# A change to a kernel

A Trainium2 kernel in Tile for eight cores. Each change is traced through the code before it is run; then its result is given, and at the end why.

## The inputs

From the reference program:

~~~python
kernel_name = 'mk_xattn_ffn_d1_seqx_r8_0e5efb'
~~~

The reference program's inputs, by name, type and shape, before any split over the cores:

~~~text
x: bfloat16 [16, 128, 256]
ctx_2048: bfloat16 [16, 128, 256]
mask_Bx1x2048_fk1: bfloat16 [16, 1, 256]
L0_xattn_Wq: bfloat16 [128, 128]
L0_xattn_bq: bfloat16 [128]
L0_xattn_Wk: bfloat16 [128, 128]
L0_xattn_bk: bfloat16 [128]
L0_xattn_Wv: bfloat16 [128, 128]
L0_xattn_bv: bfloat16 [128]
L0_ffn_w_norm: bfloat16 [256]
L0_ffn_w_gv: bfloat16 [2048, 256]
L0_ffn_w_out: bfloat16 [256, 1024]
~~~

## The kernel

This version passes the check below.

~~~python
import math
import concourse.bass as bass
import concourse.tile as tile
from concourse import mybir
BF = mybir.dt.bfloat16
F16 = mybir.dt.float16
F32 = mybir.dt.float32
ALU = mybir.AluOpType
ACTF = mybir.ActivationFunctionType
AX = mybir.AxisListType
CORES = ("core_a", "core_b", "hbm")
ALL = [list(range(8))]
EPS = 1e-5
MAGIC = 1536.0
ISQ = 1.0 / math.sqrt(8.0)
def input_shard_spec():
    return {
        "x": (CORES, None, None),
        "ctx_2048": (CORES, None, None),
        "mask_Bx1x2048_fk1": (CORES, None, None),
        "L0_ffn_w_gv": (CORES, None),
        "L0_ffn_w_out": (None, CORES),
    }
def kernel(tc, ins, outs):
    nc = tc.nc
    out = outs[0]
    from concourse.masks import make_identity
    with (
        tc.sbuf_pool(name="const", bufs=1) as cp,
        tc.sbuf_pool(name="work", bufs=2) as wp,
        tc.sbuf_pool(name="exps", bufs=6) as ep,
        tc.psum_pool(name="pbig", bufs=2) as pb,
        tc.psum_pool(name="pmm", bufs=4) as pm,
    ):
        x_sb = cp.tile([128, 2, 256], BF, name="x_sb")
        c_sb = cp.tile([128, 2, 256], BF, name="c_sb")
        wq = cp.tile([128, 128], BF, name="wq")
        wk = cp.tile([128, 128], BF, name="wk")
        wv = cp.tile([128, 128], BF, name="wv")
        bq = cp.tile([128, 1], BF, name="bq")
        bk = cp.tile([128, 1], BF, name="bk")
        bv = cp.tile([128, 128], BF, name="bv")
        ms = cp.tile([128, 2, 2], BF, name="ms")
        wn = cp.tile([128, 256], BF, name="wn")
        wgv = cp.tile([128, 2, 256], BF, name="wgv")
        wo = cp.tile([128, 2, 128], BF, name="wo")
        nc.sync.dma_start(out=x_sb[:], in_=ins["x"][:, :, :].rearrange("b c t -> c b t"))
        nc.scalar.dma_start(out=c_sb[:], in_=ins["ctx_2048"][:, :, :].rearrange("b c t -> c b t"))
        nc.sync.dma_start(out=wk[:], in_=ins["L0_xattn_Wk"][:, :])
        nc.scalar.dma_start(out=wq[:], in_=ins["L0_xattn_Wq"][:, :])
        nc.sync.dma_start(out=wv[:], in_=ins["L0_xattn_Wv"][:, :])
        nc.sync.dma_start(out=bq[:], in_=ins["L0_xattn_bq"][:].rearrange("(p o) -> p o", o=1))
        nc.sync.dma_start(out=bk[:], in_=ins["L0_xattn_bk"][:].rearrange("(p o) -> p o", o=1))
        nc.sync.dma_start(out=ms[:], in_=ins["mask_Bx1x2048_fk1"][:, 0, :].rearrange("b (k p) -> p b k", p=128))
        nc.gpsimd.dma_start(out=wgv[:], in_=ins["L0_ffn_w_gv"][:, :].rearrange("(k p) d -> p k d", p=128))
        nc.gpsimd.dma_start(out=wo[:], in_=ins["L0_ffn_w_out"][:, :].rearrange("(k p) h -> p k h", p=128))
        nc.sync.dma_start(out=bv[:], in_=ins["L0_xattn_bv"][:].partition_broadcast(128))
        nc.sync.dma_start(out=wn[:], in_=ins["L0_ffn_w_norm"][:].partition_broadcast(128))
        ident = cp.tile([128, 128], BF, name="ident")
        make_identity(nc, ident[:])
        ident16 = cp.tile([128, 128], F16, name="ident16")
        nc.vector.tensor_copy(ident16[:], ident[:])
        ones = cp.tile([128, 128], F32, name="ones")
        nc.vector.memset(ones[:], 1.0)
        mjf = cp.tile([128, 4], F32, name="mjf")
        nc.vector.reduce_sum(
            mjf[:], ident[:].rearrange("p (g j d) -> p j g d", g=4, j=4), axis=AX.XY
        )
        pw = cp.tile([128, 4], F32, name="pw")
        nc.vector.memset(pw[:], -0.5)
        nc.vector.memset(pw[:, 1:2], 0.5)
        wT = cp.tile([128, 3, 128], BF, name="wT")
        pt = pm.tile([128, 3, 128], BF, name="pt", tag="mm")
        for i, w in enumerate((wk, wq, wv)):
            nc.tensor.transpose(pt[:, i, :], w[:], ident[:])
        nc.scalar.copy(wT[:], pt[:])
        wkT, wqT, wvT = wT[:, 0, :], wT[:, 1, :], wT[:, 2, :]
        st = cp.tile([128, 2, 6], F32, name="st")
        mv = cp.tile([128, 2, 2], F32, name="mv")
        for b in range(2):
            nc.vector.bn_stats(st[:, b, :], x_sb[:, b, :])
            nc.vector.bn_aggr(mv[:, b, :], st[:, b, :])
        vps = cp.tile([128, 2], F32, name="vps")
        nc.vector.tensor_scalar(vps[:], mv[:, :, 1], EPS, None, ALU.add)
        rst = cp.tile([128, 2], F32, name="rst")
        nc.gpsimd.tensor_tensor(rst[:], vps[:], pw[:, 2:4], ALU.pow)
        xn = cp.tile([128, 2, 256], F16, name="xn")
        for b in range(2):
            nc.vector.tensor_scalar(xn[:, b, :], x_sb[:, b, :], mv[:, b, 0:1], rst[:, b : b + 1], ALU.subtract, ALU.mult)
        k_sb = cp.tile([128, 2, 256], F16, name="k_sb")
        q_sb = cp.tile([128, 2, 256], F16, name="q_sb")
        qm = cp.tile([128, 2, 4, 256], F16, name="qm")
        v_sb = cp.tile([128, 2, 2, 16, 9], F16, name="v_sb")
        pk = pm.tile([128, 2, 256], F32, name="pk", tag="mm")
        nc.tensor.matmul(pk[:], wkT, c_sb[:], start=True, stop=True)
        bk32 = cp.tile([128, 1], F32, name="bk32")
        nc.gpsimd.tensor_copy(bk32[:], bk[:])
        nc.scalar.activation(k_sb[:], pk[:], ACTF.Identity, bias=bk32[:], scale=1.0)
        pv = pm.tile([128, 2, 2, 128], F32, name="pv", tag="mm")
        for b in range(2):
            for k in range(2):
                nc.tensor.matmul(pv[:, b, k, :], c_sb[:, b, k * 128 : k * 128 + 128], wvT, start=True, stop=True)
        vt = cp.tile([128, 2, 2, 128], F32, name="vt")
        for b in range(2):
            nc.vector.tensor_tensor(vt[:, b], pv[:, b], bv[:].unsqueeze(1).broadcast_to([128, 2, 128]), ALU.add)
        ms32 = cp.tile([128, 2, 2], F32, name="ms32")
        nc.gpsimd.tensor_copy(ms32[:], ms[:])
        for b in range(2):
            for k in range(2):
                nc.vector.tensor_scalar(
                    v_sb[:, b, k, :, 0:8], vt[:, b, k, :].rearrange("p (h d) -> p h d", h=16),
                    ms32[:, b, k : k + 1], None, ALU.mult)
        nc.gpsimd.tensor_copy(v_sb[:, :, :, :, 8], ms32[:].unsqueeze(3).broadcast_to([128, 2, 2, 16]))
        pq = pm.tile([128, 2, 256], F32, name="pq", tag="mm")
        nc.tensor.matmul(pq[:], wqT, xn[:], start=True, stop=True)
        for b in range(2):
            nc.vector.tensor_scalar(q_sb[:, b, :], pq[:, b, :], bq[:], None, ALU.add)
            for j in range(4):
                nc.vector.tensor_scalar(qm[:, b, j, :], q_sb[:, b, :], mjf[:, j : j + 1], None, ALU.mult)
        wsum = cp.tile([128, 2], F32, name="wsum")
        nc.vector.tensor_reduce(wsum[:, 0:1], wgv[:].rearrange("p a b -> p (a b)"), axis=AX.X, op=ALU.add, apply_absolute_value=True)
        nc.vector.tensor_reduce(wsum[:, 1:2], wo[:].rearrange("p a b -> p (a b)"), axis=AX.X, op=ALU.add, apply_absolute_value=True)
        wsall = cp.tile([128, 8, 2], F32, name="wsall")
        with tc.collective(replica_groups=ALL, shared_outs=[wsall[:]], sems=1) as cc:
            (recv,) = cc.sems
            n = cc.remote_dma_broadcast_einops(wsall[:], wsum[:], remote_sem=recv, repeat="R p f -> S p R f")
            cc.wait_inc(recv, n, acquire=[wsall[:]])
        pw6 = pm.tile([128, 6, 128], BF, name="pw6", tag="mm")
        for d in range(2):
            for k in range(2):
                nc.tensor.transpose(pw6[:, 2 * d + k, :], wgv[:, k, d * 128 : d * 128 + 128], ident[:])
        for k in range(2):
            nc.tensor.transpose(pw6[:, 4 + k, :], wo[:, k, :], ident[:])
        wraw = cp.tile([128, 768], BF, name="wraw")
        nc.vector.tensor_copy(wraw[:], pw6[:].rearrange("p a b -> p (a b)"))
        psum_ws = pm.tile([128, 16], F32, name="psum_ws", tag="mm")
        nc.tensor.matmul(psum_ws[:], ones[:], wsall[:].rearrange("p r f -> p (r f)"), start=True, stop=True)
        tot = cp.tile([128, 2], F32, name="tot")
        nc.vector.reduce_sum(tot[:], psum_ws[:].rearrange("p (r f) -> p f r", f=2), axis=AX.X)
        mw = cp.tile([128, 2], F32, name="mw")
        nc.vector.tensor_scalar(mw[:, 0:1], tot[:, 0:1], 1.0 / (2048 * 256), EPS, ALU.mult, ALU.max)
        nc.vector.tensor_scalar(mw[:, 1:2], tot[:, 1:2], 1.0 / (1024 * 256), EPS, ALU.mult, ALU.max)
        thr = cp.tile([128, 2], F32, name="thr")
        nthr = cp.tile([128, 2], F32, name="nthr")
        nc.vector.tensor_scalar(thr[:], mw[:], 0.5, None, ALU.mult)
        nc.vector.tensor_scalar(nthr[:], mw[:], -0.5, None, ALU.mult)
        wneg = cp.tile([128, 768], BF, name="wneg")
        wqt = cp.tile([128, 768], BF, name="wqt")
        for i, (lo, hi) in enumerate(((0, 512), (512, 768))):
            nc.vector.tensor_scalar(wneg[:, lo:hi], wraw[:, lo:hi], nthr[:, i : i + 1], -1.0, ALU.is_lt, ALU.mult)
            nc.vector.scalar_tensor_tensor(wqt[:, lo:hi], wraw[:, lo:hi], thr[:, i : i + 1], wneg[:, lo:hi], ALU.is_gt, ALU.add)
        wall = cp.tile([128, 8, 768], BF, name="wall")
        with tc.collective(replica_groups=ALL, shared_outs=[wall[:]], sems=1) as cc:
            (recv,) = cc.sems
            n = cc.remote_dma_broadcast_einops(wall[:], wqt[:], remote_sem=recv, repeat="R p f -> S p R f")
            cc.wait_inc(recv, n, acquire=[wall[:]])
        o_all = [cp.tile([128, 8, 256], BF, name=f"o_all{b}") for b in range(2)]
        def attention(b):
            po = pm.tile([128, 2, 16, 9], F32, name="po", tag="mm")
            for jp in range(2):
                for gp in range(2):
                    es = []
                    for k in range(2):
                        ps = pb.tile([128, 2, 2, 256], F32, name="ps", tag="big")
                        for gi in range(2):
                            r = 32 * (2 * gp + gi)
                            nc.tensor.matmul(
                                ps[:, gi], k_sb[r : r + 32, b, k * 128 : k * 128 + 128],
                                qm[r : r + 32, b, 2 * jp : 2 * jp + 2, :], start=True, stop=True,
                                tile_position=(r, 0))
                        e = ep.tile([128, 2, 2, 256], BF, name="e", tag="e")
                        nc.scalar.activation(e[:], ps[:], ACTF.Exp, scale=ISQ)
                        es.append(e)
                    for gi in range(2):
                        for ji in range(2):
                            h = 4 * (2 * gp + gi) + 2 * jp + ji
                            for t in range(2):
                                for k in range(2):
                                    nc.tensor.matmul(
                                        po[:, t, h, :], es[k][:, gi, ji, t * 128 : t * 128 + 128],
                                        v_sb[:, b, k, h, :], start=(k == 0), stop=(k == 1))
            den = wp.tile([128, 2, 16], F32, name="den")
            nc.vector.tensor_scalar(den[:], po[:, :, :, 8], 1e-30, None, ALU.max)
            rden = wp.tile([128, 2, 16], F32, name="rden")
            nc.vector.reciprocal(rden[:], den[:])
            at = wp.tile([128, 2, 128], F16, name="at")
            for t in range(2):
                nc.vector.scalar_tensor_tensor(
                    at[:, t, :].rearrange("p (h d) -> p h d", h=16), po[:, t, :, 0:8], ms32[:, b, t : t + 1],
                    rden[:, t, :].unsqueeze(2).broadcast_to([128, 16, 8]), ALU.mult, ALU.mult)
            pa = pm.tile([128, 2, 128], F16, name="pa", tag="mm")
            for t in range(2):
                nc.tensor.transpose(pa[:, t, :], at[:, t, :], ident16[:])
            x1 = wp.tile([128, 256], F32, name="x1")
            nc.vector.tensor_tensor(x1[:], pa[:].rearrange("p a b -> p (a b)"), x_sb[:, b, :], ALU.add)
            return x1
        def ffn(b, x1):
            st2 = wp.tile([128, 6], F32, name="st2")
            mv2 = wp.tile([128, 2], F32, name="mv2")
            nc.vector.bn_stats(st2[:], x1[:])
            nc.vector.bn_aggr(mv2[:], st2[:])
            xw = wp.tile([128, 256], F32, name="xw")
            nc.vector.scalar_tensor_tensor(xw[:], x1[:], mv2[:, 0:1], wn[:], ALU.subtract, ALU.mult)
            z = wp.tile([128, 3], F32, name="z")
            nc.vector.tensor_scalar(z[:, 0:2], mv2[:, 1:2].broadcast_to([128, 2]), 1.0 + EPS, EPS * EPS, ALU.mult, ALU.add)
            nc.vector.tensor_scalar(z[:, 2:3], mv2[:, 1:2], EPS, None, ALU.add)
            p3 = wp.tile([128, 3], F32, name="p3")
            nc.gpsimd.tensor_tensor(p3[:], z[:], pw[:, 0:3], ALU.pow)
            mx = wp.tile([128, 1], F32, name="mx")
            nc.vector.tensor_reduce(mx[:], xw[:], axis=AX.X, op=ALU.max, apply_absolute_value=True)
            fl = wp.tile([128, 1], F32, name="fl")
            nc.gpsimd.tensor_scalar(fl[:], p3[:, 1:2], EPS, None, ALU.mult)
            mh = wp.tile([128, 1], F32, name="mh")
            nc.vector.tensor_scalar(mh[:], mx[:], fl[:], 1.0 / 127.0, ALU.max, ALU.mult)
            ch = wp.tile([128, 1], F32, name="ch")
            nc.vector.reciprocal(ch[:], mh[:])
            q16 = wp.tile([128, 2, 128], F16, name="q16")
            nc.vector.tensor_scalar(q16[:].rearrange("p a b -> p (a b)"), xw[:], ch[:], MAGIC, ALU.mult, ALU.add)
            pqt = pm.tile([128, 2, 128], F16, name="pqt", tag="mm")
            for d in range(2):
                nc.tensor.transpose(pqt[:, d, :], q16[:, d, :], ident16[:])
            qT = wp.tile([128, 2, 128], BF, name="qT")
            nc.vector.tensor_scalar(qT[:], pqt[:], MAGIC, None, ALU.subtract)
            a = wp.tile([128, 1], F32, name="a")
            nc.vector.tensor_scalar(a[:], mh[:], p3[:, 0:1], mw[:, 0:1], ALU.mult, ALU.mult)
            ah = wp.tile([128, 1], F32, name="ah")
            nc.vector.tensor_scalar(ah[:], a[:], 0.5, None, ALU.mult)
            ha2 = wp.tile([128, 1], F32, name="ha2")
            nc.vector.tensor_scalar(ha2[:], a[:], ah[:], None, ALU.mult)
            rha2 = wp.tile([128, 1], F32, name="rha2")
            nc.vector.reciprocal(rha2[:], ha2[:])
            fu = wp.tile([128, 1], F32, name="fu")
            nc.vector.tensor_scalar(fu[:], rha2[:], EPS, None, ALU.mult)
            hm = wp.tile([128, 1], F32, name="hm")
            nc.vector.tensor_scalar(hm[:], ha2[:], mw[:, 1:2], None, ALU.mult)
            r1 = wp.tile([128, 1], F32, name="r1")
            nc.gpsimd.tensor_scalar(r1[:], p3[:, 2:3], 1.0, None, ALU.add)
            nm = wp.tile([128, 1], F32, name="nm")
            nc.gpsimd.tensor_tensor(nm[:], mv2[:, 0:1], p3[:, 2:3], ALU.mult)
            base = wp.tile([128, 256], F32, name="base")
            nc.gpsimd.tensor_scalar(base[:], x1[:], r1[:], nm[:], ALU.mult, ALU.subtract)
            u = wp.tile([128, 2, 512], F32, name="u")
            for n in range(2):
                pg = pm.tile([128, 512], F32, name="pg", tag="mm")
                pvv = pm.tile([128, 512], F32, name="pvv", tag="mm")
                for dst, r0 in ((pg, 4 + 2 * n), (pvv, 2 * n)):
                    for d in range(2):
                        nc.tensor.matmul(
                            dst[:].rearrange("p (r o) -> p r o", r=2), qT[:, d, :],
                            wall[:, r0 : r0 + 2, d * 256 : d * 256 + 256], start=(d == 0), stop=(d == 1))
                th = wp.tile([128, 512], F32, name="th")
                nc.scalar.activation(th[:], pg[:], ACTF.Tanh, scale=ah[:])
                t2 = wp.tile([128, 512], F32, name="t2")
                nc.vector.scalar_tensor_tensor(t2[:], th[:], 1.0, pg[:], ALU.add, ALU.mult)
                nc.vector.tensor_tensor(u[:, n, :], t2[:], pvv[:], ALU.mult)
            mu = wp.tile([128, 1], F32, name="mu")
            nc.vector.tensor_reduce(mu[:], u[:].rearrange("p a b -> p (a b)"), axis=AX.X, op=ALU.max, apply_absolute_value=True)
            muc = wp.tile([128, 1], F32, name="muc")
            nc.vector.tensor_scalar(muc[:], mu[:], fu[:], 1.0 / 127.0, ALU.max, ALU.mult)
            cu = wp.tile([128, 1], F32, name="cu")
            nc.vector.reciprocal(cu[:], muc[:])
            u16 = wp.tile([128, 8, 128], F16, name="u16")
            nc.vector.tensor_scalar(u16[:].rearrange("p a b -> p (a b)"), u[:].rearrange("p a b -> p (a b)"), cu[:], MAGIC, ALU.mult, ALU.add)
            sf = wp.tile([128, 1], F32, name="sf")
            nc.vector.tensor_scalar(sf[:], muc[:], hm[:], None, ALU.mult)
            uT = wp.tile([128, 8, 128], BF, name="uT")
            put = pm.tile([128, 8, 128], F16, name="put", tag="mm")
            for n in range(8):
                nc.tensor.transpose(put[:, n, :], u16[:, n, :], ident16[:])
            nc.vector.tensor_scalar(uT[:], put[:], MAGIC, None, ALU.subtract)
            pf = pm.tile([128, 256], F32, name="pf", tag="mm")
            for n in range(8):
                nc.tensor.matmul(pf[:], uT[:, n, :], wall[:, n, 512:768], start=(n == 0), stop=(n == 7))
            ob = wp.tile([128, 256], BF, name="ob")
            nc.vector.scalar_tensor_tensor(ob[:], pf[:], sf[:], base[:], ALU.mult, ALU.add)
            oa = o_all[b]
            with tc.collective(replica_groups=ALL, shared_outs=[oa[:]], sems=1) as cc:
                (recv,) = cc.sems
                n = cc.remote_dma_broadcast_einops(oa[:], ob[:], remote_sem=recv, repeat="R p f -> S p R f")
                cc.wait_inc(recv, n, acquire=[oa[:]])
            nc.sync.dma_start(out=out[:, :, :].rearrange("(r b) c t -> b c r t", b=2)[b], in_=oa[:])
        x1a = attention(0)
        x1b = attention(1)
        ffn(0, x1a)
        ffn(1, x1b)
~~~

## The check

Each version is built for the chip and then run in the instruction-level simulator with its race detector on. The run must end, and the outputs must be finite and agree with the reference within bounds. A version can fail by a data race, a semaphore race, a deadlock, NaN or inf, wrong values, a read of memory that it has not written, or a refusal by the build. The simulator fills memory that was never written with NaN and refuses most reads of bytes that still belong to an earlier tile. Tile gives a tile its slot at its first write; tiles of one tag take their slots in the order in which the code first writes them, while other ready work may be reordered; a deadlock over slots is found when the kernel is built.

## Change 1, to the kernel above

~~~diff
--- before.py
+++ after.py
@@ -2,6 +2,7 @@
 import concourse.bass as bass
 import concourse.tile as tile
 from concourse import mybir
+from concourse.masks import make_identity
 BF = mybir.dt.bfloat16
 F16 = mybir.dt.float16
 F32 = mybir.dt.float32
@@ -24,7 +25,6 @@
 def kernel(tc, ins, outs):
     nc = tc.nc
     out = outs[0]
-    from concourse.masks import make_identity
     with (
         tc.sbuf_pool(name="const", bufs=1) as cp,
         tc.sbuf_pool(name="work", bufs=2) as wp,
@@ -40,121 +40,141 @@
         bq = cp.tile([128, 1], BF, name="bq")
         bk = cp.tile([128, 1], BF, name="bk")
         bv = cp.tile([128, 128], BF, name="bv")
-        ms = cp.tile([128, 2, 2], BF, name="ms")
+        ms = cp.tile([128, 4], BF, name="ms")
         wn = cp.tile([128, 256], BF, name="wn")
         wgv = cp.tile([128, 2, 256], BF, name="wgv")
         wo = cp.tile([128, 2, 128], BF, name="wo")
         nc.sync.dma_start(out=x_sb[:], in_=ins["x"][:, :, :].rearrange("b c t -> c b t"))
-        nc.scalar.dma_start(out=c_sb[:], in_=ins["ctx_2048"][:, :, :].rearrange("b c t -> c b t"))
-        nc.sync.dma_start(out=wk[:], in_=ins["L0_xattn_Wk"][:, :])
         nc.scalar.dma_start(out=wq[:], in_=ins["L0_xattn_Wq"][:, :])
-        nc.sync.dma_start(out=wv[:], in_=ins["L0_xattn_Wv"][:, :])
+        nc.sync.dma_start(out=c_sb[:], in_=ins["ctx_2048"][:, :, :].rearrange("b c t -> c b t"))
+        nc.scalar.dma_start(out=wk[:], in_=ins["L0_xattn_Wk"][:, :])
         nc.sync.dma_start(out=bq[:], in_=ins["L0_xattn_bq"][:].rearrange("(p o) -> p o", o=1))
         nc.sync.dma_start(out=bk[:], in_=ins["L0_xattn_bk"][:].rearrange("(p o) -> p o", o=1))
-        nc.sync.dma_start(out=ms[:], in_=ins["mask_Bx1x2048_fk1"][:, 0, :].rearrange("b (k p) -> p b k", p=128))
-        nc.gpsimd.dma_start(out=wgv[:], in_=ins["L0_ffn_w_gv"][:, :].rearrange("(k p) d -> p k d", p=128))
-        nc.gpsimd.dma_start(out=wo[:], in_=ins["L0_ffn_w_out"][:, :].rearrange("(k p) h -> p k h", p=128))
+        nc.sync.dma_start(out=wv[:], in_=ins["L0_xattn_Wv"][:, :])
         nc.sync.dma_start(out=bv[:], in_=ins["L0_xattn_bv"][:].partition_broadcast(128))
-        nc.sync.dma_start(out=wn[:], in_=ins["L0_ffn_w_norm"][:].partition_broadcast(128))
+        nc.sync.dma_start(out=ms[:], in_=ins["mask_Bx1x2048_fk1"][:, 0, :].rearrange("b (k p) -> p (b k)", p=128))
         ident = cp.tile([128, 128], BF, name="ident")
         make_identity(nc, ident[:])
-        ident16 = cp.tile([128, 128], F16, name="ident16")
-        nc.vector.tensor_copy(ident16[:], ident[:])
-        ones = cp.tile([128, 128], F32, name="ones")
-        nc.vector.memset(ones[:], 1.0)
-        mjf = cp.tile([128, 4], F32, name="mjf")
-        nc.vector.reduce_sum(
-            mjf[:], ident[:].rearrange("p (g j d) -> p j g d", g=4, j=4), axis=AX.XY
-        )
+        nc.gpsimd.dma_start(out=wgv[:], in_=ins["L0_ffn_w_gv"][:, :].rearrange("(k p) d -> p k d", p=128))
         pw = cp.tile([128, 4], F32, name="pw")
         nc.vector.memset(pw[:], -0.5)
         nc.vector.memset(pw[:, 1:2], 0.5)
-        wT = cp.tile([128, 3, 128], BF, name="wT")
-        pt = pm.tile([128, 3, 128], BF, name="pt", tag="mm")
-        for i, w in enumerate((wk, wq, wv)):
-            nc.tensor.transpose(pt[:, i, :], w[:], ident[:])
-        nc.scalar.copy(wT[:], pt[:])
-        wkT, wqT, wvT = wT[:, 0, :], wT[:, 1, :], wT[:, 2, :]
+        ones = cp.tile([128, 128], F32, name="ones")
+        nc.vector.memset(ones[:], 1.0)
+        onb = cp.tile([128, 128], BF, name="onb")
+        nc.vector.memset(onb[:], 1.0 / 128.0)
+        ident16 = cp.tile([128, 128], F16, name="ident16")
+        nc.vector.tensor_copy(ident16[:], ident[:])
+        mjf = cp.tile([128, 4], F32, name="mjf")
+        nc.vector.reduce_sum(mjf[:], ident[:].rearrange("p (g j d) -> p j g d", g=4, j=4), axis=AX.XY)
         st = cp.tile([128, 2, 6], F32, name="st")
         mv = cp.tile([128, 2, 2], F32, name="mv")
+        vps = cp.tile([128, 2], F32, name="vps")
+        rst = cp.tile([128, 2], F32, name="rst")
+        xn = cp.tile([128, 2, 256], F16, name="xn")
         for b in range(2):
             nc.vector.bn_stats(st[:, b, :], x_sb[:, b, :])
             nc.vector.bn_aggr(mv[:, b, :], st[:, b, :])
-        vps = cp.tile([128, 2], F32, name="vps")
-        nc.vector.tensor_scalar(vps[:], mv[:, :, 1], EPS, None, ALU.add)
-        rst = cp.tile([128, 2], F32, name="rst")
-        nc.gpsimd.tensor_tensor(rst[:], vps[:], pw[:, 2:4], ALU.pow)
-        xn = cp.tile([128, 2, 256], F16, name="xn")
-        for b in range(2):
-            nc.vector.tensor_scalar(xn[:, b, :], x_sb[:, b, :], mv[:, b, 0:1], rst[:, b : b + 1], ALU.subtract, ALU.mult)
+            nc.vector.tensor_scalar(vps[:, b : b + 1], mv[:, b, 1:2], EPS, None, ALU.add)
+            nc.gpsimd.tensor_tensor(rst[:, b : b + 1], vps[:, b : b + 1], pw[:, 0:1], ALU.pow)
+        wqT = cp.tile([128, 128], BF, name="wqT")
+        wkT = cp.tile([128, 128], BF, name="wkT")
+        wvT = cp.tile([128, 128], BF, name="wvT")
+        for w, wt in ((wq, wqT), (wk, wkT), (wv, wvT)):
+            pt = pm.tile([128, 128], BF, name="pt", tag="mm")
+            nc.tensor.transpose(pt[:], w[:], ident[:])
+            nc.scalar.copy(wt[:], pt[:])
         k_sb = cp.tile([128, 2, 256], F16, name="k_sb")
-        q_sb = cp.tile([128, 2, 256], F16, name="q_sb")
         qm = cp.tile([128, 2, 4, 256], F16, name="qm")
-        v_sb = cp.tile([128, 2, 2, 16, 9], F16, name="v_sb")
-        pk = pm.tile([128, 2, 256], F32, name="pk", tag="mm")
-        nc.tensor.matmul(pk[:], wkT, c_sb[:], start=True, stop=True)
+        v_sb = cp.tile([128, 4, 16, 9], F16, name="v_sb")
+        bq32 = cp.tile([128, 1], F32, name="bq32")
+        bqj = cp.tile([128, 4], F32, name="bqj")
         bk32 = cp.tile([128, 1], F32, name="bk32")
         nc.gpsimd.tensor_copy(bk32[:], bk[:])
-        nc.scalar.activation(k_sb[:], pk[:], ACTF.Identity, bias=bk32[:], scale=1.0)
-        pv = pm.tile([128, 2, 2, 128], F32, name="pv", tag="mm")
-        for b in range(2):
+        nc.gpsimd.tensor_copy(bq32[:], bq[:])
+        nc.gpsimd.tensor_tensor(bqj[:], mjf[:], bq32[:].broadcast_to([128, 4]), ALU.mult)
+        def kq(b):
+            pk = pm.tile([128, 256], F32, name="pk", tag="mm")
+            nc.tensor.matmul(pk[:], wkT[:], c_sb[:, b, :], start=True, stop=True)
+            nc.scalar.activation(k_sb[:, b, :], pk[:], ACTF.Identity, bias=bk32[:], scale=1.0)
+            nc.vector.tensor_scalar(xn[:, b, :], x_sb[:, b, :], mv[:, b, 0:1], rst[:, b : b + 1], ALU.subtract, ALU.mult)
+            pq = pm.tile([128, 256], F32, name="pq", tag="mm")
+            nc.tensor.matmul(pq[:], wqT[:], xn[:, b, :], start=True, stop=True)
+            for j in range(4):
+                if j % 2 == 1 and b == 0:
+                    nc.scalar.activation(qm[:, b, j, :], pq[:], ACTF.Identity, bias=bqj[:, j : j + 1], scale=mjf[:, j : j + 1])
+                else:
+                    nc.vector.tensor_scalar(qm[:, b, j, :], pq[:], bq32[:], mjf[:, j : j + 1], ALU.add, ALU.mult)
+        kq(0)
+        ms32 = cp.tile([128, 4], F32, name="ms32")
+        am = cp.tile([128, 2], F32, name="am")
+        dm = cp.tile([128, 4, 128], F16, name="dm")
+        def vprep():
+            pv = pm.tile([128, 4, 128], F32, name="pv", tag="mm")
+            for i in range(4):
+                nc.tensor.matmul(pv[:, i, :], c_sb[:, i // 2, (i % 2) * 128 : (i % 2) * 128 + 128], wvT[:], start=True, stop=False)
+                nc.tensor.matmul(pv[:, i, :], onb[:], bv[:], start=False, stop=True)
+            nc.gpsimd.tensor_copy(ms32[:], ms[:])
+            nc.vector.tensor_tensor(
+                v_sb[:, :, :, 0:8], pv[:].rearrange("p i (h d) -> p i h d", h=16),
+                ms32[:].unsqueeze(2).unsqueeze(3).broadcast_to([128, 4, 16, 8]), ALU.mult)
+            pms = pm.tile([128, 4], F32, name="pms", tag="mm")
+            nc.tensor.matmul(pms[:], ones[:], ms32[:], start=True, stop=True)
+            sm = cp.tile([128, 2], F32, name="sm")
+            nc.vector.reduce_sum(sm[:], pms[:].rearrange("p (b k) -> p b k", b=2), axis=AX.X)
+            nc.vector.tensor_scalar(am[:], sm[:], 0.0, None, ALU.is_le)
+            msd = cp.tile([128, 4], F32, name="msd")
+            nc.vector.tensor_tensor(
+                msd[:].rearrange("p (b k) -> p b k", b=2), ms32[:].rearrange("p (b k) -> p b k", b=2),
+                am[:].unsqueeze(2).broadcast_to([128, 2, 2]), ALU.add)
+            nc.vector.tensor_copy(v_sb[:, :, :, 8], msd[:].unsqueeze(2).broadcast_to([128, 4, 16]))
+            for i in range(4):
+                nc.vector.tensor_scalar(dm[:, i, :], ident16[:], ms32[:, i : i + 1], None, ALU.mult)
+        wall = cp.tile([128, 8, 768], BF, name="wall")
+        mw = cp.tile([128, 2], F32, name="mw")
+        wnf = cp.tile([128, 256], F32, name="wnf")
+        wraw = cp.tile([128, 768], BF, name="wraw")
+        wsum = cp.tile([128, 2], F32, name="wsum")
+        wsall = cp.tile([128, 8, 2], F32, name="wsall")
+        def wprep1():
+            nc.gpsimd.dma_start(out=wo[:], in_=ins["L0_ffn_w_out"][:, :].rearrange("(k p) h -> p k h", p=128))
+            nc.gpsimd.dma_start(out=wn[:], in_=ins["L0_ffn_w_norm"][:].partition_broadcast(128))
+            nc.vector.tensor_reduce(wsum[:, 0:1], wgv[:].rearrange("p a b -> p (a b)"), axis=AX.X, op=ALU.add, apply_absolute_value=True)
+            nc.vector.tensor_reduce(wsum[:, 1:2], wo[:].rearrange("p a b -> p (a b)"), axis=AX.X, op=ALU.add, apply_absolute_value=True)
+            with tc.collective(replica_groups=ALL, shared_outs=[wsall[:]], sems=1) as cc:
+                (recv,) = cc.sems
+                n = cc.remote_dma_broadcast_einops(wsall[:], wsum[:], remote_sem=recv, repeat="R p f -> S p R f")
+                cc.wait_inc(recv, n, acquire=[wsall[:]])
+            pw6 = pm.tile([128, 6, 128], BF, name="pw6", tag="mm")
+            for d in range(2):
+                for k in range(2):
+                    nc.tensor.transpose(pw6[:, 2 * d + k, :], wgv[:, k, d * 128 : d * 128 + 128], ident[:])
             for k in range(2):
-                nc.tensor.matmul(pv[:, b, k, :], c_sb[:, b, k * 128 : k * 128 + 128], wvT, start=True, stop=True)
-        vt = cp.tile([128, 2, 2, 128], F32, name="vt")
-        for b in range(2):
-            nc.vector.tensor_tensor(vt[:, b], pv[:, b], bv[:].unsqueeze(1).broadcast_to([128, 2, 128]), ALU.add)
-        ms32 = cp.tile([128, 2, 2], F32, name="ms32")
-        nc.gpsimd.tensor_copy(ms32[:], ms[:])
-        for b in range(2):
-            for k in range(2):
-                nc.vector.tensor_scalar(
-                    v_sb[:, b, k, :, 0:8], vt[:, b, k, :].rearrange("p (h d) -> p h d", h=16),
-                    ms32[:, b, k : k + 1], None, ALU.mult)
-        nc.gpsimd.tensor_copy(v_sb[:, :, :, :, 8], ms32[:].unsqueeze(3).broadcast_to([128, 2, 2, 16]))
-        pq = pm.tile([128, 2, 256], F32, name="pq", tag="mm")
-        nc.tensor.matmul(pq[:], wqT, xn[:], start=True, stop=True)
-        for b in range(2):
-            nc.vector.tensor_scalar(q_sb[:, b, :], pq[:, b, :], bq[:], None, ALU.add)
-            for j in range(4):
-                nc.vector.tensor_scalar(qm[:, b, j, :], q_sb[:, b, :], mjf[:, j : j + 1], None, ALU.mult)
-        wsum = cp.tile([128, 2], F32, name="wsum")
-        nc.vector.tensor_reduce(wsum[:, 0:1], wgv[:].rearrange("p a b -> p (a b)"), axis=AX.X, op=ALU.add, apply_absolute_value=True)
-        nc.vector.tensor_reduce(wsum[:, 1:2], wo[:].rearrange("p a b -> p (a b)"), axis=AX.X, op=ALU.add, apply_absolute_value=True)
-        wsall = cp.tile([128, 8, 2], F32, name="wsall")
-        with tc.collective(replica_groups=ALL, shared_outs=[wsall[:]], sems=1) as cc:
-            (recv,) = cc.sems
-            n = cc.remote_dma_broadcast_einops(wsall[:], wsum[:], remote_sem=recv, repeat="R p f -> S p R f")
-            cc.wait_inc(recv, n, acquire=[wsall[:]])
-        pw6 = pm.tile([128, 6, 128], BF, name="pw6", tag="mm")
-        for d in range(2):
-            for k in range(2):
-                nc.tensor.transpose(pw6[:, 2 * d + k, :], wgv[:, k, d * 128 : d * 128 + 128], ident[:])
-        for k in range(2):
-            nc.tensor.transpose(pw6[:, 4 + k, :], wo[:, k, :], ident[:])
-        wraw = cp.tile([128, 768], BF, name="wraw")
-        nc.vector.tensor_copy(wraw[:], pw6[:].rearrange("p a b -> p (a b)"))
-        psum_ws = pm.tile([128, 16], F32, name="psum_ws", tag="mm")
-        nc.tensor.matmul(psum_ws[:], ones[:], wsall[:].rearrange("p r f -> p (r f)"), start=True, stop=True)
-        tot = cp.tile([128, 2], F32, name="tot")
-        nc.vector.reduce_sum(tot[:], psum_ws[:].rearrange("p (r f) -> p f r", f=2), axis=AX.X)
-        mw = cp.tile([128, 2], F32, name="mw")
-        nc.vector.tensor_scalar(mw[:, 0:1], tot[:, 0:1], 1.0 / (2048 * 256), EPS, ALU.mult, ALU.max)
-        nc.vector.tensor_scalar(mw[:, 1:2], tot[:, 1:2], 1.0 / (1024 * 256), EPS, ALU.mult, ALU.max)
-        thr = cp.tile([128, 2], F32, name="thr")
-        nthr = cp.tile([128, 2], F32, name="nthr")
-        nc.vector.tensor_scalar(thr[:], mw[:], 0.5, None, ALU.mult)
-        nc.vector.tensor_scalar(nthr[:], mw[:], -0.5, None, ALU.mult)
-        wneg = cp.tile([128, 768], BF, name="wneg")
-        wqt = cp.tile([128, 768], BF, name="wqt")
-        for i, (lo, hi) in enumerate(((0, 512), (512, 768))):
-            nc.vector.tensor_scalar(wneg[:, lo:hi], wraw[:, lo:hi], nthr[:, i : i + 1], -1.0, ALU.is_lt, ALU.mult)
-            nc.vector.scalar_tensor_tensor(wqt[:, lo:hi], wraw[:, lo:hi], thr[:, i : i + 1], wneg[:, lo:hi], ALU.is_gt, ALU.add)
-        wall = cp.tile([128, 8, 768], BF, name="wall")
-        with tc.collective(replica_groups=ALL, shared_outs=[wall[:]], sems=1) as cc:
-            (recv,) = cc.sems
-            n = cc.remote_dma_broadcast_einops(wall[:], wqt[:], remote_sem=recv, repeat="R p f -> S p R f")
-            cc.wait_inc(recv, n, acquire=[wall[:]])
+                nc.tensor.transpose(pw6[:, 4 + k, :], wo[:, k, :], ident[:])
+            nc.vector.tensor_copy(wraw[:], pw6[:].rearrange("p a b -> p (a b)"))
+            nc.vector.tensor_scalar(wnf[:], wn[:], 1.0 / EPS, None, ALU.mult)
+        def wprep2():
+            pws = pm.tile([128, 16], F32, name="pws", tag="mm")
+            nc.tensor.matmul(pws[:], ones[:], wsall[:].rearrange("p r f -> p (r f)"), start=True, stop=True)
+            tot = cp.tile([128, 2], F32, name="tot")
+            nc.vector.reduce_sum(tot[:], pws[:].rearrange("p (r f) -> p f r", f=2), axis=AX.X)
+            nc.vector.tensor_scalar(mw[:, 0:1], tot[:, 0:1], 1.0 / (2048 * 256), EPS, ALU.mult, ALU.max)
+            nc.vector.tensor_scalar(mw[:, 1:2], tot[:, 1:2], 1.0 / (1024 * 256), EPS, ALU.mult, ALU.max)
+            thr = cp.tile([128, 2], F32, name="thr")
+            nthr = cp.tile([128, 2], F32, name="nthr")
+            nc.vector.tensor_scalar(nthr[:], mw[:], -0.5, None, ALU.mult)
+            nc.vector.tensor_scalar(thr[:], mw[:], 0.5, None, ALU.mult)
+            wneg = cp.tile([128, 768], BF, name="wneg")
+            wqt = cp.tile([128, 768], BF, name="wqt")
+            for i, (lo, hi) in enumerate(((0, 512), (512, 768))):
+                nc.vector.tensor_scalar(wneg[:, lo:hi], wraw[:, lo:hi], nthr[:, i : i + 1], -1.0, ALU.is_lt, ALU.mult)
+                nc.vector.scalar_tensor_tensor(wqt[:, lo:hi], wraw[:, lo:hi], thr[:, i : i + 1], wneg[:, lo:hi], ALU.is_gt, ALU.add)
+            with tc.collective(replica_groups=ALL, shared_outs=[wall[:]], sems=1) as cc:
+                (recv,) = cc.sems
+                n = cc.remote_dma_broadcast_einops(wall[:], wqt[:], remote_sem=recv, repeat="R p f -> S p R f")
+                cc.wait_inc(recv, n, acquire=[wall[:]])
         o_all = [cp.tile([128, 8, 256], BF, name=f"o_all{b}") for b in range(2)]
+        x1s = {}
         def attention(b):
             po = pm.tile([128, 2, 16, 9], F32, name="po", tag="mm")
             for jp in range(2):
@@ -171,6 +191,8 @@
                         e = ep.tile([128, 2, 2, 256], BF, name="e", tag="e")
                         nc.scalar.activation(e[:], ps[:], ACTF.Exp, scale=ISQ)
                         es.append(e)
+                    if b == 0 and jp == 0 and gp == 0:
+                        yield
                     for gi in range(2):
                         for ji in range(2):
                             h = 4 * (2 * gp + gi) + 2 * jp + ji
@@ -178,40 +200,37 @@
                                 for k in range(2):
                                     nc.tensor.matmul(
                                         po[:, t, h, :], es[k][:, gi, ji, t * 128 : t * 128 + 128],
-                                        v_sb[:, b, k, h, :], start=(k == 0), stop=(k == 1))
-            den = wp.tile([128, 2, 16], F32, name="den")
-            nc.vector.tensor_scalar(den[:], po[:, :, :, 8], 1e-30, None, ALU.max)
+                                        v_sb[:, 2 * b + k, h, :], start=(k == 0), stop=(k == 1))
+                    yield
             rden = wp.tile([128, 2, 16], F32, name="rden")
-            nc.vector.reciprocal(rden[:], den[:])
+            nc.vector.reciprocal(rden[:], po[:, :, :, 8])
             at = wp.tile([128, 2, 128], F16, name="at")
+            nc.vector.tensor_tensor(
+                at[:].rearrange("p t (h d) -> p t h d", h=16), po[:, :, :, 0:8],
+                rden[:].unsqueeze(3).broadcast_to([128, 2, 16, 8]), ALU.mult)
+            px = pm.tile([128, 256], F32, name="px", tag="mm")
+            nc.tensor.matmul(px[:], ident[:], x_sb[:, b, :], start=True, stop=False)
             for t in range(2):
-                nc.vector.scalar_tensor_tensor(
-                    at[:, t, :].rearrange("p (h d) -> p h d", h=16), po[:, t, :, 0:8], ms32[:, b, t : t + 1],
-                    rden[:, t, :].unsqueeze(2).broadcast_to([128, 16, 8]), ALU.mult, ALU.mult)
-            pa = pm.tile([128, 2, 128], F16, name="pa", tag="mm")
-            for t in range(2):
-                nc.tensor.transpose(pa[:, t, :], at[:, t, :], ident16[:])
-            x1 = wp.tile([128, 256], F32, name="x1")
-            nc.vector.tensor_tensor(x1[:], pa[:].rearrange("p a b -> p (a b)"), x_sb[:, b, :], ALU.add)
-            return x1
-        def ffn(b, x1):
+                nc.tensor.matmul(px[:, t * 128 : t * 128 + 128], at[:, t, :], dm[:, 2 * b + t, :], start=False, stop=(t == 1))
+            x1s[b] = px
+            yield
+        def ffn(b, tail):
+            px = x1s[b]
             st2 = wp.tile([128, 6], F32, name="st2")
             mv2 = wp.tile([128, 2], F32, name="mv2")
-            nc.vector.bn_stats(st2[:], x1[:])
+            nc.vector.bn_stats(st2[:], px[:])
             nc.vector.bn_aggr(mv2[:], st2[:])
+            z = wp.tile([128, 2], F32, name="z")
+            nc.vector.tensor_scalar(z[:, 0:1], mv2[:, 1:2], 1.0 + EPS, EPS * EPS, ALU.mult, ALU.add)
+            si = wp.tile([128, 1], F32, name="si")
+            nc.gpsimd.tensor_tensor(si[:], z[:, 0:1], pw[:, 1:2], ALU.pow)
             xw = wp.tile([128, 256], F32, name="xw")
-            nc.vector.scalar_tensor_tensor(xw[:], x1[:], mv2[:, 0:1], wn[:], ALU.subtract, ALU.mult)
-            z = wp.tile([128, 3], F32, name="z")
-            nc.vector.tensor_scalar(z[:, 0:2], mv2[:, 1:2].broadcast_to([128, 2]), 1.0 + EPS, EPS * EPS, ALU.mult, ALU.add)
-            nc.vector.tensor_scalar(z[:, 2:3], mv2[:, 1:2], EPS, None, ALU.add)
-            p3 = wp.tile([128, 3], F32, name="p3")
-            nc.gpsimd.tensor_tensor(p3[:], z[:], pw[:, 0:3], ALU.pow)
+            nc.vector.scalar_tensor_tensor(xw[:], px[:], mv2[:, 0:1], wnf[:], ALU.subtract, ALU.mult)
             mx = wp.tile([128, 1], F32, name="mx")
             nc.vector.tensor_reduce(mx[:], xw[:], axis=AX.X, op=ALU.max, apply_absolute_value=True)
-            fl = wp.tile([128, 1], F32, name="fl")
-            nc.gpsimd.tensor_scalar(fl[:], p3[:, 1:2], EPS, None, ALU.mult)
+            yield
             mh = wp.tile([128, 1], F32, name="mh")
-            nc.vector.tensor_scalar(mh[:], mx[:], fl[:], 1.0 / 127.0, ALU.max, ALU.mult)
+            nc.vector.tensor_scalar(mh[:], mx[:], si[:], 1.0 / 127.0, ALU.max, ALU.mult)
             ch = wp.tile([128, 1], F32, name="ch")
             nc.vector.reciprocal(ch[:], mh[:])
             q16 = wp.tile([128, 2, 128], F16, name="q16")
@@ -221,53 +240,93 @@
                 nc.tensor.transpose(pqt[:, d, :], q16[:, d, :], ident16[:])
             qT = wp.tile([128, 2, 128], BF, name="qT")
             nc.vector.tensor_scalar(qT[:], pqt[:], MAGIC, None, ALU.subtract)
+            nc.vector.tensor_scalar(z[:, 1:2], mv2[:, 1:2], EPS, None, ALU.add)
+            p3 = wp.tile([128, 2], F32, name="p3")
+            nc.gpsimd.tensor_tensor(p3[:], z[:], pw[:, 2:4], ALU.pow)
+            sw = wp.tile([128, 1], F32, name="sw")
+            nc.vector.tensor_scalar(sw[:], p3[:, 0:1], mw[:, 0:1], EPS, ALU.mult, ALU.mult)
             a = wp.tile([128, 1], F32, name="a")
-            nc.vector.tensor_scalar(a[:], mh[:], p3[:, 0:1], mw[:, 0:1], ALU.mult, ALU.mult)
+            nc.vector.tensor_scalar(a[:], mh[:], sw[:], None, ALU.mult)
             ah = wp.tile([128, 1], F32, name="ah")
             nc.vector.tensor_scalar(ah[:], a[:], 0.5, None, ALU.mult)
-            ha2 = wp.tile([128, 1], F32, name="ha2")
-            nc.vector.tensor_scalar(ha2[:], a[:], ah[:], None, ALU.mult)
-            rha2 = wp.tile([128, 1], F32, name="rha2")
-            nc.vector.reciprocal(rha2[:], ha2[:])
+            yield
+            fs = wp.tile([128, 1], F32, name="fs")
+            if tail:
+                nc.vector.tensor_scalar(fs[:], a[:], 1.0, None, ALU.mult)
+            else:
+                nc.vector.tensor_scalar(fs[:], a[:], ah[:], None, ALU.mult)
+            rfs = wp.tile([128, 1], F32, name="rfs")
+            nc.vector.reciprocal(rfs[:], fs[:])
             fu = wp.tile([128, 1], F32, name="fu")
-            nc.vector.tensor_scalar(fu[:], rha2[:], EPS, None, ALU.mult)
+            nc.vector.tensor_scalar(fu[:], rfs[:], EPS, None, ALU.mult)
             hm = wp.tile([128, 1], F32, name="hm")
-            nc.vector.tensor_scalar(hm[:], ha2[:], mw[:, 1:2], None, ALU.mult)
+            nc.vector.tensor_scalar(hm[:], fs[:], mw[:, 1:2], None, ALU.mult)
             r1 = wp.tile([128, 1], F32, name="r1")
-            nc.gpsimd.tensor_scalar(r1[:], p3[:, 2:3], 1.0, None, ALU.add)
+            nc.vector.tensor_scalar(r1[:], p3[:, 1:2], 1.0, None, ALU.add)
             nm = wp.tile([128, 1], F32, name="nm")
-            nc.gpsimd.tensor_tensor(nm[:], mv2[:, 0:1], p3[:, 2:3], ALU.mult)
+            nc.vector.scalar_tensor_tensor(nm[:], mv2[:, 0:1], -1.0, p3[:, 1:2], ALU.mult, ALU.mult)
             base = wp.tile([128, 256], F32, name="base")
-            nc.gpsimd.tensor_scalar(base[:], x1[:], r1[:], nm[:], ALU.mult, ALU.subtract)
+            if tail:
+                nc.scalar.activation(base[:], px[:], ACTF.Identity, bias=nm[:], scale=r1[:])
+            else:
+                nc.vector.tensor_scalar(base[:], px[:], r1[:], nm[:], ALU.mult, ALU.add)
+            yield
             u = wp.tile([128, 2, 512], F32, name="u")
+            mu2 = wp.tile([128, 2], F32, name="mu2")
             for n in range(2):
-                pg = pm.tile([128, 512], F32, name="pg", tag="mm")
-                pvv = pm.tile([128, 512], F32, name="pvv", tag="mm")
+                if tail:
+                    pgv = pb.tile([128, 2, 512], F32, name="pgv", tag="big")
+                    pg, pvv = pgv[:, 0, :], pgv[:, 1, :]
+                else:
+                    pg = pm.tile([128, 512], F32, name="pg", tag="mm")[:]
+                    pvv = pm.tile([128, 512], F32, name="pvv", tag="mm")[:]
                 for dst, r0 in ((pg, 4 + 2 * n), (pvv, 2 * n)):
                     for d in range(2):
                         nc.tensor.matmul(
-                            dst[:].rearrange("p (r o) -> p r o", r=2), qT[:, d, :],
+                            dst.rearrange("p (r o) -> p r o", r=2), qT[:, d, :],
                             wall[:, r0 : r0 + 2, d * 256 : d * 256 + 256], start=(d == 0), stop=(d == 1))
-                th = wp.tile([128, 512], F32, name="th")
-                nc.scalar.activation(th[:], pg[:], ACTF.Tanh, scale=ah[:])
-                t2 = wp.tile([128, 512], F32, name="t2")
-                nc.vector.scalar_tensor_tensor(t2[:], th[:], 1.0, pg[:], ALU.add, ALU.mult)
-                nc.vector.tensor_tensor(u[:, n, :], t2[:], pvv[:], ALU.mult)
+                if tail:
+                    sg = wp.tile([128, 512], F32, name="sg")
+                    nc.scalar.activation(sg[:], pg, ACTF.Silu, scale=a[:])
+                    nc.vector.tensor_tensor(u[:, n, :], sg[:], pvv, ALU.mult)
+                else:
+                    th = wp.tile([128, 512], F32, name="th")
+                    nc.scalar.activation(th[:], pg, ACTF.Tanh, scale=ah[:])
+                    t2 = wp.tile([128, 512], F32, name="t2")
+                    nc.vector.scalar_tensor_tensor(t2[:], th[:], 1.0, pg, ALU.add, ALU.mult)
+                    nc.vector.tensor_tensor(u[:, n, :], t2[:], pvv, ALU.mult)
+                nc.vector.tensor_reduce(mu2[:, n : n + 1], u[:, n, :], axis=AX.X, op=ALU.max, apply_absolute_value=True)
+                yield
             mu = wp.tile([128, 1], F32, name="mu")
-            nc.vector.tensor_reduce(mu[:], u[:].rearrange("p a b -> p (a b)"), axis=AX.X, op=ALU.max, apply_absolute_value=True)
+            nc.vector.tensor_scalar(mu[:], mu2[:, 0:1], mu2[:, 1:2], fu[:], ALU.max, ALU.max)
             muc = wp.tile([128, 1], F32, name="muc")
-            nc.vector.tensor_scalar(muc[:], mu[:], fu[:], 1.0 / 127.0, ALU.max, ALU.mult)
+            nc.vector.tensor_scalar(muc[:], mu[:], 1.0 / 127.0, None, ALU.mult)
             cu = wp.tile([128, 1], F32, name="cu")
             nc.vector.reciprocal(cu[:], muc[:])
             u16 = wp.tile([128, 8, 128], F16, name="u16")
-            nc.vector.tensor_scalar(u16[:].rearrange("p a b -> p (a b)"), u[:].rearrange("p a b -> p (a b)"), cu[:], MAGIC, ALU.mult, ALU.add)
-            sf = wp.tile([128, 1], F32, name="sf")
-            nc.vector.tensor_scalar(sf[:], muc[:], hm[:], None, ALU.mult)
+            uf = u[:].rearrange("p a b -> p (a b)")
+            u16f = u16[:].rearrange("p a b -> p (a b)")
             uT = wp.tile([128, 8, 128], BF, name="uT")
             put = pm.tile([128, 8, 128], F16, name="put", tag="mm")
+            sf = wp.tile([128, 1], F32, name="sf")
+            if tail:
+                magic = cp.tile([128, 1], F32, name="magic")
+                nc.gpsimd.memset(magic[:], MAGIC)
+                nc.vector.tensor_scalar(u16f[:, 0:512], uf[:, 0:512], cu[:], MAGIC, ALU.mult, ALU.add)
+                nc.scalar.activation(u16f[:, 512:], uf[:, 512:], ACTF.Identity, bias=magic[:], scale=cu[:])
+            else:
+                nc.vector.tensor_scalar(u16f, uf, cu[:], MAGIC, ALU.mult, ALU.add)
+            nc.vector.tensor_scalar(sf[:], muc[:], hm[:], None, ALU.mult)
             for n in range(8):
                 nc.tensor.transpose(put[:, n, :], u16[:, n, :], ident16[:])
-            nc.vector.tensor_scalar(uT[:], put[:], MAGIC, None, ALU.subtract)
+            if tail:
+                nmagic = cp.tile([128, 1], F32, name="nmagic")
+                nc.gpsimd.memset(nmagic[:], -MAGIC)
+                nc.vector.tensor_scalar(uT[:, 0:4], put[:, 0:4], MAGIC, None, ALU.subtract)
+                nc.scalar.activation(uT[:, 4:8], put[:, 4:8], ACTF.Identity, bias=nmagic[:], scale=1.0)
+            else:
+                nc.vector.tensor_scalar(uT[:], put[:], MAGIC, None, ALU.subtract)
+            yield
             pf = pm.tile([128, 256], F32, name="pf", tag="mm")
             for n in range(8):
                 nc.tensor.matmul(pf[:], uT[:, n, :], wall[:, n, 512:768], start=(n == 0), stop=(n == 7))
@@ -279,7 +338,29 @@
                 n = cc.remote_dma_broadcast_einops(oa[:], ob[:], remote_sem=recv, repeat="R p f -> S p R f")
                 cc.wait_inc(recv, n, acquire=[oa[:]])
             nc.sync.dma_start(out=out[:, :, :].rearrange("(r b) c t -> b c r t", b=2)[b], in_=oa[:])
-        x1a = attention(0)
-        x1b = attention(1)
-        ffn(0, x1a)
-        ffn(1, x1b)
+            yield
+        at0 = attention(0)
+        next(at0)
+        vprep()
+        next(at0)
+        next(at0)
+        kq(1)
+        wprep1()
+        next(at0)
+        next(at0)
+        wprep2()
+        next(at0)
+        at1 = attention(1)
+        f0 = ffn(0, False)
+        next(at1)
+        next(f0), next(f0)
+        next(at1)
+        next(f0), next(f0)
+        next(at1)
+        next(f0), next(f0)
+        next(at1)
+        next(at1)
+        for _ in f0:
+            pass
+        for _ in ffn(1, True):
+            pass
~~~

### Trace

1. The diff, in order.
- Import: `make_identity` moves to module level.
- Loads: `ms` becomes `[128, 4]`; loads change queues; `wo` and `wn` load later from gpsimd.
- Constants: `onb` is added and `pw` is built earlier. `vps` and `rst` are computed per batch.
- Weights: three `pt` tiles (tag "mm") replace one, feeding `wqT`, `wkT`, `wvT`.
- `kq(b)`: per-batch `pk` and `pq`; `q_sb` goes; `bq32` and `bqj` are added.
- `vprep`: the bias moves into the PE, `v_sb` becomes `[128, 4, 16, 9]`, and `pms`, `sm`, `am`, `msd`, `dm` are added.
- `wprep1`/`wprep2`: the two weight collectives, with `wnf` added.
- `attention`: a generator; `px` replaces `pa` and `x1`.
- `ffn`: a generator with a `tail` form (Silu, `pgv` in tag "big", work split between ACT and DVE).
- Driver: explicit `next` calls.

2. Does the driver make every producer precede its reader? `attention(0)` yields once before its first `po` matmul, once after each of four (jp, gp) pairs, and once after `px`: six. The driver calls `next(at0)` six times. The first emits two `ps`/`e` pairs, then `vprep()` writes `v_sb` and `dm`, then the second call issues `po`. `attention(1)` has five yields and five `next(at1)`; `kq(1)` precedes them. `ffn(0)` yields after `mx`, `ah`, `base`, each n, and `uT`: six, matched by three pairs, and the closing loop finishes it. `x1s[0]` is set by the sixth `next(at0)`, before `next(f0)`; `x1s[1]` by the fifth `next(at1)`, before `ffn(1, True)`. `wprep2` has issued the `mw` and `wall` writes before `ffn(0)` reads them.

3. Can four "mm" slots deadlock? `pb` holds 2 tiles of 4096 bytes, which is 4 banks; `pm` holds the other 4. First-write order is `pt`×3, `pk`, `pq`, `pv`, `pms`, `po0`, `pk`, `pq`, `pw6`, `pws`, `px0`, `po1`, `pqt`, `pg`, `pvv`, `pg`, `pvv`, `put`, `px1`, `pf`, then the tail's `pqt`, `put`, `pf`.
Long holders: `po0` lasts from its first write to `at`, spanning `pk`, `pq`, `pw6`, `pws`, each released by readers emitted right after it, so three slots remain for turnover. `px0` lasts to `base`; beside it stand `po1` and `pqt`. `base` is emitted before the first `pg`, so at the FFN matmuls `po1`, `pg` and `pvv` need three slots. The second pair takes the fourth slot and one freed by `t2`, which precedes it. At `px1` the holders are `po1`, `px1` and possibly `put`. No slot waits on a reader emitted after the claimant.

4. Do the other pools turn over? `e` has six slots and at most two tiles straddle a yield. The tail's `pgv` is `[128, 2, 512]` F32, 4096 bytes, equal to `ps`; both are claimed after the last `ps`, whose `Exp` readers precede. Work tiles occur once per batch for two buffers; `sg` rotates twice. SBUF growth is a few KiB on a small total.

5. Does `pv` accumulate correctly? For each i, `start=True, stop=False` with `c_sb`, then `pv[:, i, :], onb[:], bv[:], start=False`. The second lands while the bits of those columns are set. The next i's start clears bits across the bank, but earlier groups are complete, and the Trainium skill's PSUM page says only bits are cleared, not data. `onb` is 1/128, exact in BF16, and 128 equal rows sum to `bv`.

6. Does `px` accumulate? `px[:], ident[:], x_sb[:, b, :], start=True` covers all 256 columns; both halves then use `start=False` on columns 0–127 and 128–255, whose bits are set, so both add. Only t=1 carries `stop`; is the first half left open? The same PSUM page says last_mm has no observable effect on hardware, so values are complete there. No other group starts in that bank while the tile lives. The product is `at[:, t, :]` transposed times a diagonal of `ms32[:, 2b+t]`, giving at[token, channel] × mask[token]: the old transpose with the query mask.

7. Is the mask layout consistent? `"b (k p) -> p (b k)"` has b step 256 and k step 128, so the merged step is 128 with count 4; column 2b+k matches `v_sb[:, 2 * b + k, h, :]`, `dm` index 2b+t and `c_sb[:, i // 2, ...]`. The merge is uniform.

8. Can the bare `reciprocal` divide by zero? The clamp 1e-30 is gone. `ones` times `ms32` gives the mask totals on every partition; `sm` adds the two k. If the total is 0, `am` is 1 and column 8 becomes 1, so the denominator is a positive sum of exponentials while the numerator stays 0. Otherwise `am` is 0 and the denominator is as before. It closes with `msd`.

9. `qm`: DVE does (pq + bq)·mjf; ACT does pq·mjf + bqj with `bqj = mjf * bq32`. These agree. ACT and DVE both read the `pq` bank; Tile serialises same-bank accesses of two engines. The same answers the shared reads of `put`.

10. FFN algebra. `wnf` is wn/EPS, so `xw` and `mx` grow by 1/EPS; the floor becomes `si` = sqrt(z), formerly EPS·sqrt(z); `mh` is the old value over EPS and `xw*ch` is unchanged. `sw` multiplies by z^-0.5, mw and EPS, so `a` is the old `a`. `pw[:, 2:4]` is -0.5 twice, matching z and var+EPS; `pw[:, 1:2]` is 0.5 for `si`. `nm` is negated and added, where the old code subtracted.

11. Tail algebra: Silu(a·pg)·pvv must be scaled by a, and `fs` is a. The non-tail form keeps a·ah. `fu` = EPS/fs and `hm` = fs·mw1 follow in both. `mu` takes the maximum of both halves and `fu`, then 1/127. ACT's rounding to F16 through `bias=magic[:]`, 1536 ± 127, uses the unit spacing of F16 between 1024 and 2048, like DVE. `nmagic` removes it exactly. Silu is in the Trainium skill's list of ScalarE functions; the simulator's coverage of it is not shown.

12. Operand legality. GpSimd touches no PSUM, for example in `bqj`, `rst`, `si`, `p3` and the memsets; `base` from `px` moved to DVE or ACT because `px` is PSUM. Each DVE operation has at most one PSUM tensor: `po` with `rden`, `pv` with `ms32`, `pg` with `th`, `pvv` with `sg`. Pointer scalar pairs are both F32. Free patterns are at most three dims. Both operands of the new F32 matmul for `pms` are F32; `at` and `dm` are both F16.

13. Collectives keep their order on every core: `wsall`, `wall`, `o_all0`, `o_all1`, one semaphore each with its own `wait_inc`. `wsum` needs only local loads, so no core waits on a later peer action.

14. Weighing: no fault was found. The riskiest new access is the PSUM-resident `px`, seeded by one 256-column matmul and extended in halves; it closes with `start=False` on columns already set, and `base` releases its slot before `pg`. Residual doubt lies in Silu support and the half-covered stop flag. The forecast is a pass.

Verdict before the run: it passes the check (chance of passing: 81 in 100).

### Result

The version passed the check.

## Why change 1 passed

A near version read memory that it had not written, or went out of bounds:

~~~text
concourse.bass_interp.WorkerFailure: Worker process crashed during simulation: 1 (exit code 1), 2 (exit code 1), 3 (exit code 1), 5 (exit code 1), 6 (exit code 1), 7 (exit code 1), 8 (exit code 1)
Worker 1 raised RuntimeError: Attempt to read data for sbuf tensor v_sb_174 (id: 34) accessed memory that's uninitialized
(The other workers' errors are in this exception's `raised`, and on stderr.)
~~~

From that version to this one:

~~~diff
--- before.py
+++ after.py
@@ -192,4 +192,6 @@
                         nc.scalar.activation(e[:], ps[:], ACTF.Exp, scale=ISQ)
                         es.append(e)
+                    if b == 0 and jp == 0 and gp == 0:
+                        yield
                     for gi in range(2):
                         for ji in range(2):
@@ -342,4 +344,5 @@
         vprep()
         next(at0)
+        next(at0)
         kq(1)
         wprep1()
~~~

The easiest place to break was the order between `vprep()` and the first `po` matmul. The code of `attention` runs only as far as each `next` drives it, so the driver fixes the order in which instructions are traced. The first `next(at0)` must emit the scores and `Exp`, but not the matmul that takes `v_sb[:, 2 * b + k, h, :]`, because `vprep()` writes `v_sb` only afterwards. The line `if b == 0 and jp == 0 and gp == 0:` with its `yield` stops it there, and the extra `next(at0)` brings the calls to six, one for each yield.

The near version has neither. Its first `next(at0)` also emits the first pair's `po` matmuls, before any instruction has written `v_sb`. Tile orders accesses from the history it has traced, so a read traced before both writes of `v_sb`, which are in `vprep()`, does not wait for them. The message names exactly that tensor: "Attempt to read data for sbuf tensor v_sb_174" as "uninitialized". The message does not name the reading instruction; the `po` matmuls are the only readers of `v_sb`.

In the kernel before the change, `v_sb` was written in straight-line code before `attention(0)` was called. That the bytes were unwritten comes from the message; that the read was traced first comes from the order in the code.

On a chip. No chip run of this version is shown, and a pass in the simulator leaves that open.

The trace in hindsight. Step 2 decided it: it set the first `next(at0)` and `vprep()` against the first `po` matmul, though step 14 ranked `px` as the riskier access.

Step 2 is false in one count. It gives `ffn(0)` "six, matched by three pairs"; there are seven yields, the seventh after the output `dma_start`, and the closing `for _ in f0` loop consumes it. The order is unaffected.

Step 4 is false in "Work tiles occur once per batch" with only `sg` as exception: `th` and `t2` are also made twice, inside the non-tail loop over n.

The pass settles, for the simulator, the doubts on Silu and on `px` having `stop` only on its second half. Steps 3 and 9 lean on Tile's slot and bank handling.

To carry over. When a kernel is interleaved through generators, list the producers each `next` emits before the first reader, and check that a `yield` parts a reader from a tile that the driver writes between two calls.
